# A change to a kernel

A Trainium2 kernel in raw Bass. Each change is traced through the code before it is run; then its result is given, and at the end why.

## The kernel

This version passes the check below.

~~~python
from contextlib import ExitStack
import numpy as np
import concourse.bass as bass
from concourse import mybir
P = 128
QUAD = 32
TILES_PER_PAIR = 2
CHUNK = 4
GROUP = 4
GROUPS_PER_UNIT = 16
def dlrm_tower(nc, table, dense, ids, W1, b1, W2, b2, W3, out):
    fp32, int32 = mybir.dt.float32, mybir.dt.int32
    ALU, ACT = mybir.AluOpType, mybir.ActivationFunctionType
    B, F = ids.shape
    D = dense.shape[1]
    N1, N2 = W2.shape
    V = F + 1
    KT = -(-F // 4)
    last_rows = (F - 4 * (KT - 1)) * QUAD
    PAIRS = B // (P * TILES_PER_PAIR)
    NS = P * TILES_PER_PAIR
    UNITS = P // (GROUP * GROUPS_PER_UNIT)
    CHUNKS = -(-V // CHUNK)
    C1, C2 = N1 // P, N2 // P
    first_pair_row = D + F
    last_dense_row = first_pair_row + F * (F - 1) // 2
    DMA = 16
    evacs = [(CHUNKS + 1) // 2, CHUNKS // 2]
    with ExitStack() as ctx:
        def sb(name, shape, dt=fp32):
            return ctx.enter_context(nc.sbuf_tensor(name, shape, dt))
        def sem(name):
            return ctx.enter_context(nc.semaphore(name))
        ids_sb = sb("ids_sb", [P, TILES_PER_PAIR, F], int32)
        rows = sb("rows", [P, TILES_PER_PAIR, V, D])
        vecs_t = sb("vecs_t", [D, TILES_PER_PAIR, P, QUAD])
        dense_t = sb("dense_t", [D, NS])
        dots = sb("dots", [P, KT, NS])
        h1 = sb("h1", [P, C1, NS])
        h2 = sb("h2", [P, C2, NS])
        y = sb("y", [1, B])
        w_dots = sb("w_dots", [P, KT, N1])
        w_dense = sb("w_dense", [D, 2, N1])
        w2 = sb("w2", [P, C1, N2])
        w3 = sb("w3", [P, C2])
        bias1 = sb("bias1", [P, C1])
        bias2 = sb("bias2", [P, C2])
        ident = sb("ident", [P, P])
        chunk_ps = [ctx.enter_context(nc.psum_tensor(f"chunk_ps{b}", [P, CHUNK, P], fp32)) for b in range(2)]
        gram_ps = ctx.enter_context(nc.psum_tensor("gram_ps", [P, GROUPS_PER_UNIT, P], fp32))
        mlp_ps = [ctx.enter_context(nc.psum_tensor(f"mlp_ps{b}", [P, 2, NS], fp32)) for b in range(2)]
        ids_landed = [sem(f"ids_landed{h}") for h in range(TILES_PER_PAIR)]
        dense_landed = [sem(f"dense_landed{h}") for h in range(TILES_PER_PAIR)]
        rows_landed = [sem(f"rows_landed{h}") for h in range(TILES_PER_PAIR)]
        gathers_begun = sem("gathers_begun")
        weights_landed = sem("weights_landed")
        w_dots_zeroed = sem("w_dots_zeroed")
        w_dense_landed = sem("w_dense_landed")
        w_dense_summed = sem("w_dense_summed")
        ident_zeroed = sem("ident_zeroed")
        ident_ready = sem("ident_ready")
        pads_zeroed = sem("pads_zeroed")
        transposed = [sem(f"transposed{b}") for b in range(2)]
        chunk_moved = [sem(f"chunk_moved{b}") for b in range(2)]
        gram_ready = sem("gram_ready")
        dots_moved = [sem(f"dots_moved{e}") for e in range(2)]
        layer1_ready = [sem(f"layer1_ready{b}") for b in range(2)]
        h1_ready = [sem(f"h1_ready{b}") for b in range(2)]
        layer2_ready = [sem(f"layer2_ready{b}") for b in range(2)]
        h2_ready = [sem(f"h2_ready{b}") for b in range(2)]
        y_ps_ready = sem("y_ps_ready")
        y_moved = sem("y_moved")
        out_written = sem("out_written")
        ids_of = ids.rearrange("(i h p) f -> i h p f", h=TILES_PER_PAIR, p=P)
        dense_of = dense.rearrange("(i h p) d -> i h p d", h=TILES_PER_PAIR, p=P)
        def slot_used(i, h):
            return (i * TILES_PER_PAIR + h - TILES_PER_PAIR + 1) * evacs[0]
        def move_chunk(engine_copy, b, c, h):
            n = min(CHUNK, V - CHUNK * c)
            if c == CHUNKS - 1:
                engine_copy(dense_t[:, h * P:(h + 1) * P], chunk_ps[b][:, n - 1, :])
            return engine_copy(vecs_t[:, h, :, CHUNK * c:CHUNK * c + n].rearrange("d s v -> d v s"),
                               chunk_ps[b][:, 0:n, :])
        def move_dots(engine_copy, blocks, h, u):
            at = h * P + u * GROUP * GROUPS_PER_UNIT
            for s in blocks:
                for q in range(4):
                    n = len(range(q, F, 4))
                    last = engine_copy(
                        dots[q * QUAD:(q + 1) * QUAD, 0:n, at + s:at + GROUP * GROUPS_PER_UNIT:GROUP]
                        .rearrange("f k g -> f g k"),
                        gram_ps[s * QUAD:(s + 1) * QUAD, :, s * F + q:(s + 1) * F:4])
            return last
        block = ctx.enter_context(nc.Block())
        @block.sync
        def _(sp):
            for h in range(TILES_PER_PAIR):
                sp.dma_start(ids_sb[:, h, :], ids_of[0, h]).then_inc(ids_landed[h], DMA)
                sp.dma_start(rows[:, h, F, :], dense_of[0, h]).then_inc(dense_landed[h], DMA)
            with sp.Fori(1, PAIRS) as i:
                for h in range(TILES_PER_PAIR):
                    sp.wait_ge(rows_landed[h], i * (F * DMA))
                    sp.dma_start(ids_sb[:, h, :], ids_of[bass.ds(i, 1), h].rearrange("o p f -> (o p) f")).then_inc(ids_landed[h], DMA)
                    sp.wait_ge(transposed[0], slot_used(i, h))
                    sp.dma_start(rows[:, h, F, :], dense_of[bass.ds(i, 1), h].rearrange("o p d -> (o p) d")).then_inc(dense_landed[h], DMA)
            sp.wait_ge(y_moved, PAIRS)
            sp.dma_start(out.rearrange("b o -> o b"), y[:], allow_slow_non_contiguous=True).then_inc(out_written, DMA)
            sp.wait_ge(out_written, DMA)
        @block.gpsimd
        def _(pool):
            nc.gpsimd.memset(ident[:], 0.0).then_inc(ident_zeroed, 1)
            pool.wait_ge(ident_zeroed, 1)
            nc.gpsimd.affine_select(out=ident[:], in_=ident[:], compare_op=ALU.not_equal, fill=1.0,
                                    base=0, pattern=[[-1, P]], channel_multiplier=1).then_inc(ident_ready, 1)
            def gather(h):
                for f in range(F):
                    nc.gpsimd.indirect_dma_start(
                        out=rows[:, h, f, :], out_offset=None, in_=table[f],
                        in_offset=bass.IndirectOffsetOnAxis(ap=ids_sb[:, h, f:f + 1], axis=0),
                    ).then_inc(rows_landed[h], DMA)
            for h in range(TILES_PER_PAIR):
                pool.wait_ge(ids_landed[h], DMA)
                gather(h)
            with pool.Fori(1, PAIRS) as i:
                for h in range(TILES_PER_PAIR):
                    pool.wait_ge(ids_landed[h], (i + 1) * DMA)
                    pool.wait_ge(transposed[0], slot_used(i, h))
                    pool.sem_inc(gathers_begun, 1)
                    gather(h)
        @block.scalar
        def _(act):
            def copy(out_ap, in_ap):
                return nc.scalar.activation(out_ap, in_ap, ACT.Copy)
            act.dma_start(w_dense[:, 0, :], W1[0:D, :]).then_inc(w_dense_landed, DMA)
            act.dma_start(w_dense[:, 1, :], W1[last_dense_row:last_dense_row + D, :]).then_inc(w_dense_landed, DMA)
            act.dma_start(w2[:], W2.rearrange("(c p) n -> p c n", p=P)).then_inc(weights_landed, DMA)
            act.dma_start(w3[:], W3.rearrange("(c p) o -> p (c o)", p=P), allow_slow_non_contiguous=True).then_inc(weights_landed, DMA)
            act.dma_start(bias1[:], b1.rearrange("(c p) -> p c", p=P), allow_slow_non_contiguous=True).then_inc(weights_landed, DMA)
            act.dma_start(bias2[:], b2.rearrange("(c p) -> p c", p=P), allow_slow_non_contiguous=True).then_inc(weights_landed, DMA)
            act.wait_ge(w_dots_zeroed, 1)
            row = first_pair_row
            for g in range(F - 1):
                at, n = (g % 4) * QUAD, F - 1 - g
                act.dma_start(w_dots[at + g + 1:at + F, g // 4, :], W1[row:row + n, :]).then_inc(weights_landed, DMA)
                row += n
            for q in range(4):
                at, n = q * QUAD + F, len(range(q, F, 4))
                act.dma_start(w_dots[at:at + 1, 0:n, :],
                              W1[D + q:D + F:4, :].rearrange("(o k) n -> o k n", o=1)).then_inc(weights_landed, DMA)
            with act.Fori(0, PAIRS) as i:
                for h in range(TILES_PER_PAIR):
                    for c in range(1, CHUNKS, 2):
                        act.wait_ge(transposed[1], (i * TILES_PER_PAIR + h) * evacs[1] + c // 2 + 1)
                        move_chunk(copy, 1, c, h).then_inc(chunk_moved[1], 1)
                    for u in range(UNITS):
                        act.wait_ge(gram_ready, (i * TILES_PER_PAIR + h) * UNITS + u + 1)
                        move_dots(copy, (2, 3), h, u).then_inc(dots_moved[1], 1)
                act.wait_ge(layer1_ready[1], i + 1)
                for c in range(2, 4):
                    last = nc.scalar.activation(h1[:, c, :], mlp_ps[1][:, c - 2, :], ACT.Relu, bias=bias1[:, c:c + 1])
                last.then_inc(h1_ready[1], 1)
                act.wait_ge(layer2_ready[1], i + 1)
                nc.scalar.activation(h2[:, 1, :], mlp_ps[1][:, 0, :], ACT.Relu, bias=bias2[:, 1:2]).then_inc(h2_ready[1], 1)
        @block.vector
        def _(dve):
            nc.vector.memset(w_dots[:], 0.0).then_inc(w_dots_zeroed, 1)
            nc.vector.memset(vecs_t[:, :, :, V:QUAD], 0.0).then_inc(pads_zeroed, 1)
            dve.wait_ge(w_dense_landed, 2 * DMA)
            nc.vector.tensor_tensor(w_dense[:, 0, :], w_dense[:, 0, :], w_dense[:, 1, :], ALU.add).then_inc(w_dense_summed, 1)
            dve.wait_ge(weights_landed, (4 + F - 1 + 4) * DMA)
            with dve.Fori(0, PAIRS) as i:
                for h in range(TILES_PER_PAIR):
                    for c in range(0, CHUNKS, 2):
                        dve.wait_ge(transposed[0], (i * TILES_PER_PAIR + h) * evacs[0] + c // 2 + 1)
                        move_chunk(nc.vector.tensor_copy, 0, c, h).then_inc(chunk_moved[0], 1)
                    for u in range(UNITS):
                        dve.wait_ge(gram_ready, (i * TILES_PER_PAIR + h) * UNITS + u + 1)
                        move_dots(nc.vector.tensor_copy, (0, 1), h, u).then_inc(dots_moved[0], 1)
                dve.wait_ge(layer1_ready[0], i + 1)
                for c in range(2):
                    last = nc.vector.tensor_scalar(h1[:, c, :], mlp_ps[0][:, c, :], bias1[:, c:c + 1], 0.0, ALU.add, ALU.max)
                last.then_inc(h1_ready[0], 1)
                dve.wait_ge(layer2_ready[0], i + 1)
                nc.vector.tensor_scalar(h2[:, 0, :], mlp_ps[0][:, 0, :], bias2[:, 0:1], 0.0, ALU.add, ALU.max).then_inc(h2_ready[0], 1)
                dve.wait_ge(y_ps_ready, i + 1)
                nc.vector.tensor_scalar(y[:, bass.ds(i * NS, NS)], mlp_ps[0][0:1, 1, :], 1.0, None, ALU.mult).then_inc(y_moved, 1)
        @block.tensor
        def _(pe):
            pe.wait_ge(ident_ready, 1)
            pe.wait_ge(pads_zeroed, 1)
            pe.wait_ge(w_dense_summed, 1)
            pe.wait_ge(weights_landed, (4 + F - 1 + 4) * DMA)
            with pe.Fori(0, PAIRS) as i:
                for h in range(TILES_PER_PAIR):
                    tile = i * TILES_PER_PAIR + h
                    pe.wait_ge(rows_landed[h], (i + 1) * (F * DMA))
                    pe.wait_ge(dense_landed[h], (i + 1) * DMA)
                    for c in range(CHUNKS):
                        b = c % 2
                        if c >= 2:
                            pe.wait_ge(chunk_moved[b], tile * evacs[b] + c // 2)
                        for v in range(CHUNK * c, min(V, CHUNK * (c + 1))):
                            last = nc.tensor.transpose(chunk_ps[b][:, v - CHUNK * c, :], rows[:, h, v, :], ident[:])
                        last.then_inc(transposed[b], 1)
                    for b in range(2):
                        pe.wait_ge(chunk_moved[b], tile * evacs[b] + evacs[b])
                    for u in range(UNITS):
                        if (h, u) != (0, 0):
                            for e in range(2):
                                pe.wait_ge(dots_moved[e], tile * UNITS + u)
                        for n in range(GROUPS_PER_UNIT):
                            at = (u * GROUPS_PER_UNIT + n) * GROUP
                            last = nc.tensor.matmul(
                                gram_ps[:, n, 0:GROUP * F].rearrange("p (s g) -> p s g", s=GROUP),
                                vecs_t[:, h, at:at + GROUP, :].rearrange("d s v -> d (s v)"),
                                vecs_t[:, h, at:at + GROUP, 0:F], start=True, stop=True)
                        last.then_inc(gram_ready, 1)
                for e in range(2):
                    pe.wait_ge(dots_moved[e], (i + 1) * (TILES_PER_PAIR * UNITS))
                for c in range(C1):
                    to, cols = mlp_ps[c // 2][:, c % 2, :], slice(c * P, (c + 1) * P)
                    nc.tensor.matmul(to, w_dense[:, 0, cols], dense_t[:], start=True, stop=False)
                    for k in range(KT):
                        n = last_rows if k == KT - 1 else P
                        last = nc.tensor.matmul(to, w_dots[0:n, k, cols], dots[0:n, k, :], start=False, stop=(k == KT - 1))
                    if c % 2:
                        last.then_inc(layer1_ready[c // 2], 1)
                for b in range(2):
                    pe.wait_ge(h1_ready[b], i + 1)
                for m in range(C2):
                    for c in range(C1):
                        last = nc.tensor.matmul(mlp_ps[m][:, 0, :], w2[:, c, m * P:(m + 1) * P], h1[:, c, :],
                                                start=(c == 0), stop=(c == C1 - 1))
                    last.then_inc(layer2_ready[m], 1)
                for b in range(2):
                    pe.wait_ge(h2_ready[b], i + 1)
                for m in range(C2):
                    last = nc.tensor.matmul(mlp_ps[0][0:1, 1, :], w3[:, m:m + 1], h2[:, m, :],
                                            start=(m == 0), stop=(m == C2 - 1))
                last.then_inc(y_ps_ready, 1)
def kernel(**inputs):
    import concourse.bacc as bacc
    from concourse.bass_utils import run_bass_kernel_spmd
    nc = bacc.Bacc("TRN2", target_bir_lowering=False, num_devices=1)
    arrays, aps = {}, {}
    for name, a in inputs.items():
        a = np.ascontiguousarray(a)
        arrays[f"in_{name}"] = a
        aps[name] = nc.dram_tensor(f"in_{name}", a.shape, mybir.dt.from_np(a.dtype), kind="ExternalInput").ap()
    B, F = inputs["ids"].shape
    out = nc.dram_tensor("out_y", (B, 1), mybir.dt.float32, kind="ExternalOutput").ap()
    dlrm_tower(nc, [aps[f"tbl_{f}"] for f in range(F)], aps["r_dense_features"], aps["ids"],
               aps["W_top1"], aps["b_top1"], aps["W_top2"], aps["b_top2"], aps["W_top3"], out)
    return run_bass_kernel_spmd(nc, [arrays], core_ids=[0]).results[0]["out_y"]
~~~

## The check

Each version is built for the chip and then run in the instruction-level simulator with its race detector on. The run must end, and the outputs must be finite and agree with the reference within bounds. A version can fail by a data race, a semaphore race, a deadlock, NaN or inf, wrong values, a read of memory that it has not written, or a refusal by the build. The simulator fills memory that was never written with NaN and refuses most reads of bytes that still belong to an earlier tile.

## Change 1, to the kernel above

~~~diff
--- before.py
+++ after.py
@@ -4,12 +4,31 @@
 from concourse import mybir
 P = 128
 QUAD = 32
-TILES_PER_PAIR = 2
+TILES = 2
 CHUNK = 4
 GROUP = 4
 GROUPS_PER_UNIT = 16
-def dlrm_tower(nc, table, dense, ids, W1, b1, W2, b2, W3, out):
-    fp32, int32 = mybir.dt.float32, mybir.dt.int32
+ROWS_AT_MOST = 1024
+SLOTS = 4
+ON_CHIP = (9, 14, 15, 16, 24, 25)
+CHUNK_VECTORS = [[0, 1, 2, 3], [4, 5, 6, 7], [10, 11, 12, 13], [17, 18, 19, 20], [21, 22, 23], [8, 26]]
+DOT_BLOCKS = {0: (0,), 1: (1, 2, 3)}
+STEPS = [("transpose 0", 0), ("transpose 0", 1), ("layer 1", 0), ("look up", 0), ("transpose 0", 2), ("look up", 1),
+         ("layer 1", 1), ("look up", 2), ("transpose 0", 3), ("look up", 3), ("transpose 0", 4), ("layer 1", 2),
+         ("look up", 4), ("transpose 0", 5), ("look up", 5), ("gram", 0)] \
+    + [("transpose 1", n) for n in range(6)] \
+    + [("gram", 1), ("layer 1", 3), ("gram", 2), ("layer 2", 0), ("gram", 3), ("layer 3", 0)]
+DMA = 16
+def runs_of(vectors):
+    runs = []
+    for n, v in enumerate(vectors):
+        if runs and v == runs[-1][0] + runs[-1][1]:
+            runs[-1][1] += 1
+        else:
+            runs.append([v, 1, n])
+    return runs
+def dlrm_tower(nc, table, dense, ids, ids_t, W1, b1, W2, b2, W3, out):
+    fp32, fp32r, int32 = mybir.dt.float32, mybir.dt.float32r, mybir.dt.int32
     ALU, ACT = mybir.AluOpType, mybir.ActivationFunctionType
     B, F = ids.shape
     D = dense.shape[1]
@@ -17,25 +36,43 @@
     V = F + 1
     KT = -(-F // 4)
     last_rows = (F - 4 * (KT - 1)) * QUAD
-    PAIRS = B // (P * TILES_PER_PAIR)
-    NS = P * TILES_PER_PAIR
+    NS = P * TILES
+    PAIRS = B // NS
     UNITS = P // (GROUP * GROUPS_PER_UNIT)
-    CHUNKS = -(-V // CHUNK)
     C1, C2 = N1 // P, N2 // P
     first_pair_row = D + F
     last_dense_row = first_pair_row + F * (F - 1) // 2
-    DMA = 16
-    evacs = [(CHUNKS + 1) // 2, CHUNKS // 2]
+    WEIGHT_DMAS = 4 + (F - 1) + 4
+    gathered = [f for f in range(F) if f not in ON_CHIP]
+    sources = gathered + [F]
+    G, X = len(gathered), len(ON_CHIP)
+    TR = table[ON_CHIP[0]].shape[0]
+    M = ROWS_AT_MOST // P
+    TP = TR // M
+    assert all(table[f].shape[0] == TR for f in ON_CHIP) and TP * M == TR
+    CHUNKS = len(CHUNK_VECTORS)
+    assert sorted(sum(CHUNK_VECTORS, [])) == sources
+    fills = [step for step in STEPS if step[0] in ("look up", "transpose 0", "transpose 1")]
+    PER_BANK = len(fills) // 2
+    assert len(fills) == X + 2 * CHUNKS == 2 * PER_BANK
+    def fill_no(kind, n):
+        at = fills.index((kind, n))
+        return at % 2, at // 2
     with ExitStack() as ctx:
         def sb(name, shape, dt=fp32):
             return ctx.enter_context(nc.sbuf_tensor(name, shape, dt))
         def sem(name):
             return ctx.enter_context(nc.semaphore(name))
-        ids_sb = sb("ids_sb", [P, TILES_PER_PAIR, F], int32)
-        rows = sb("rows", [P, TILES_PER_PAIR, V, D])
-        vecs_t = sb("vecs_t", [D, TILES_PER_PAIR, P, QUAD])
-        dense_t = sb("dense_t", [D, NS])
-        dots = sb("dots", [P, KT, NS])
+        ids_sb = sb("ids_sb", [P, SLOTS, F], int32)
+        rows = sb("rows", [P, SLOTS, len(sources), D])
+        ids_wide = sb("ids_wide", [TP, X, NS], int32)
+        row_id = sb("row_id", [TP, M], int32)
+        onehot = sb("onehot", [TP, 2, M, NS], fp32r)
+        table_hi = sb("table_hi", [TP, X, M, D], fp32r)
+        table_lo = sb("table_lo", [TP, X, M, D], fp32r)
+        vecs = sb("vecs", [D, NS, QUAD])
+        dense_t = sb("dense_t", [D, 2, NS])
+        dots = sb("dots", [P, 2, KT, NS])
         h1 = sb("h1", [P, C1, NS])
         h2 = sb("h2", [P, C2, NS])
         y = sb("y", [1, B])
@@ -46,63 +83,114 @@
         bias1 = sb("bias1", [P, C1])
         bias2 = sb("bias2", [P, C2])
         ident = sb("ident", [P, P])
-        chunk_ps = [ctx.enter_context(nc.psum_tensor(f"chunk_ps{b}", [P, CHUNK, P], fp32)) for b in range(2)]
+        staging = [dots[0:TP, 1, 0:M * D // NS, :], h1[0:TP, 0:M * D // NS, :]]
+        fill_ps = [ctx.enter_context(nc.psum_tensor(f"fill_ps{b}", [P, CHUNK, P], fp32)) for b in range(2)]
         gram_ps = ctx.enter_context(nc.psum_tensor("gram_ps", [P, GROUPS_PER_UNIT, P], fp32))
         mlp_ps = [ctx.enter_context(nc.psum_tensor(f"mlp_ps{b}", [P, 2, NS], fp32)) for b in range(2)]
-        ids_landed = [sem(f"ids_landed{h}") for h in range(TILES_PER_PAIR)]
-        dense_landed = [sem(f"dense_landed{h}") for h in range(TILES_PER_PAIR)]
-        rows_landed = [sem(f"rows_landed{h}") for h in range(TILES_PER_PAIR)]
+        looked_up = [fill_ps[b][:].rearrange("d v s -> d (v s)")[:, 0:NS] for b in range(2)]
+        ids_landed = [sem(f"ids_landed{s}") for s in range(SLOTS)]
+        dense_landed = [sem(f"dense_landed{s}") for s in range(SLOTS)]
+        rows_landed = [sem(f"rows_landed{s}") for s in range(SLOTS)]
         gathers_begun = sem("gathers_begun")
+        ids_wide_landed = sem("ids_wide_landed")
+        table_landed = [sem(f"table_landed{s}") for s in range(2)]
+        table_hi_ready = sem("table_hi_ready")
+        table_lo_ready = sem("table_lo_ready")
         weights_landed = sem("weights_landed")
         w_dots_zeroed = sem("w_dots_zeroed")
         w_dense_landed = sem("w_dense_landed")
         w_dense_summed = sem("w_dense_summed")
         ident_zeroed = sem("ident_zeroed")
         ident_ready = sem("ident_ready")
+        row_id_ready = sem("row_id_ready")
         pads_zeroed = sem("pads_zeroed")
-        transposed = [sem(f"transposed{b}") for b in range(2)]
-        chunk_moved = [sem(f"chunk_moved{b}") for b in range(2)]
+        onehot_ready = sem("onehot_ready")
+        filled = [sem(f"filled{b}") for b in range(2)]
+        moved = [sem(f"moved{b}") for b in range(2)]
         gram_ready = sem("gram_ready")
         dots_moved = [sem(f"dots_moved{e}") for e in range(2)]
-        layer1_ready = [sem(f"layer1_ready{b}") for b in range(2)]
-        h1_ready = [sem(f"h1_ready{b}") for b in range(2)]
-        layer2_ready = [sem(f"layer2_ready{b}") for b in range(2)]
-        h2_ready = [sem(f"h2_ready{b}") for b in range(2)]
+        layer1_ready = sem("layer1_ready")
+        h1_ready = sem("h1_ready")
+        layer2_ready = sem("layer2_ready")
+        h2_ready = sem("h2_ready")
         y_ps_ready = sem("y_ps_ready")
         y_moved = sem("y_moved")
         out_written = sem("out_written")
-        ids_of = ids.rearrange("(i h p) f -> i h p f", h=TILES_PER_PAIR, p=P)
-        dense_of = dense.rearrange("(i h p) d -> i h p d", h=TILES_PER_PAIR, p=P)
-        def slot_used(i, h):
-            return (i * TILES_PER_PAIR + h - TILES_PER_PAIR + 1) * evacs[0]
-        def move_chunk(engine_copy, b, c, h):
-            n = min(CHUNK, V - CHUNK * c)
-            if c == CHUNKS - 1:
-                engine_copy(dense_t[:, h * P:(h + 1) * P], chunk_ps[b][:, n - 1, :])
-            return engine_copy(vecs_t[:, h, :, CHUNK * c:CHUNK * c + n].rearrange("d s v -> d v s"),
-                               chunk_ps[b][:, 0:n, :])
-        def move_dots(engine_copy, blocks, h, u):
+        ids_of = ids.rearrange("(q s p) f -> q s p f", s=SLOTS, p=P)
+        dense_of = dense.rearrange("(q s p) d -> q s p d", s=SLOTS, p=P)
+        def run_pairs(engine, pair):
+            pair(0, 0, False)
+            pair(0, 1, True)
+            with engine.Fori(1, PAIRS // 2) as q:
+                for p in range(2):
+                    pair(q, p, True)
+        def before(q, p):
+            return (q, 0) if p else (q - 1, 1)
+        def move_fill(copy, b, kind, n, p):
+            if kind == "look up":
+                return copy(vecs[:, :, ON_CHIP[n]], looked_up[b])
+            h = int(kind[-1])
+            for f, m, at in runs_of(CHUNK_VECTORS[n]):
+                last = copy(vecs[:, h * P:(h + 1) * P, f:f + m].rearrange("d s v -> d v s"), fill_ps[b][:, at:at + m, :])
+                if f + m == V:
+                    last = copy(dense_t[:, p, h * P:(h + 1) * P], fill_ps[b][:, at + m - 1, :])
+            return last
+        def move_dots(copy, blocks, p, h, u):
             at = h * P + u * GROUP * GROUPS_PER_UNIT
             for s in blocks:
-                for q in range(4):
-                    n = len(range(q, F, 4))
-                    last = engine_copy(
-                        dots[q * QUAD:(q + 1) * QUAD, 0:n, at + s:at + GROUP * GROUPS_PER_UNIT:GROUP]
+                for r in range(4):
+                    n = len(range(r, F, 4))
+                    last = copy(
+                        dots[r * QUAD:(r + 1) * QUAD, p, 0:n, at + s:at + GROUP * GROUPS_PER_UNIT:GROUP]
                         .rearrange("f k g -> f g k"),
-                        gram_ps[s * QUAD:(s + 1) * QUAD, :, s * F + q:(s + 1) * F:4])
+                        gram_ps[s * QUAD:(s + 1) * QUAD, :, s * F + r:(s + 1) * F:4])
             return last
         block = ctx.enter_context(nc.Block())
         @block.sync
         def _(sp):
-            for h in range(TILES_PER_PAIR):
-                sp.dma_start(ids_sb[:, h, :], ids_of[0, h]).then_inc(ids_landed[h], DMA)
-                sp.dma_start(rows[:, h, F, :], dense_of[0, h]).then_inc(dense_landed[h], DMA)
-            with sp.Fori(1, PAIRS) as i:
-                for h in range(TILES_PER_PAIR):
-                    sp.wait_ge(rows_landed[h], i * (F * DMA))
-                    sp.dma_start(ids_sb[:, h, :], ids_of[bass.ds(i, 1), h].rearrange("o p f -> (o p) f")).then_inc(ids_landed[h], DMA)
-                    sp.wait_ge(transposed[0], slot_used(i, h))
-                    sp.dma_start(rows[:, h, F, :], dense_of[bass.ds(i, 1), h].rearrange("o p d -> (o p) d")).then_inc(dense_landed[h], DMA)
+            sp.dma_start(ids_sb[:, 0, :], ids_of[0, 0]).then_inc(ids_landed[0], DMA)
+            sp.dma_start(ids_wide[:], ids_t[:, 0:NS].partition_broadcast(TP)).then_inc(ids_wide_landed, DMA)
+            for x, f in enumerate(ON_CHIP):
+                if x >= 2:
+                    sp.wait_ge(table_lo_ready, x - 1)
+                sp.dma_start(staging[x % 2].rearrange("p a b -> p (a b)"),
+                             table[f].rearrange("(p m) d -> p (m d)", m=M)).then_inc(table_landed[x % 2], DMA)
+                if x < SLOTS:
+                    if x:
+                        sp.dma_start(ids_sb[:, x, :], ids_of[0, x]).then_inc(ids_landed[x], DMA)
+                    sp.dma_start(rows[:, x, G, :], dense_of[0, x]).then_inc(dense_landed[x], DMA)
+            sp.dma_start(w_dense[:, 0, :], W1[0:D, :]).then_inc(w_dense_landed, DMA)
+            sp.dma_start(w_dense[:, 1, :], W1[last_dense_row:last_dense_row + D, :]).then_inc(w_dense_landed, DMA)
+            sp.dma_start(w2[:], W2.rearrange("(c p) n -> p c n", p=P)).then_inc(weights_landed, DMA)
+            sp.dma_start(w3[:], W3.rearrange("(c p) o -> p (c o)", p=P), allow_slow_non_contiguous=True).then_inc(weights_landed, DMA)
+            sp.dma_start(bias1[:], b1.rearrange("(c p) -> p c", p=P), allow_slow_non_contiguous=True).then_inc(weights_landed, DMA)
+            sp.dma_start(bias2[:], b2.rearrange("(c p) -> p c", p=P), allow_slow_non_contiguous=True).then_inc(weights_landed, DMA)
+            sp.wait_ge(w_dots_zeroed, 1)
+            row = first_pair_row
+            for g in range(F - 1):
+                at, n = (g % 4) * QUAD, F - 1 - g
+                sp.dma_start(w_dots[at + g + 1:at + F, g // 4, :], W1[row:row + n, :]).then_inc(weights_landed, DMA)
+                row += n
+            for r in range(4):
+                at, n = r * QUAD + F, len(range(r, F, 4))
+                sp.dma_start(w_dots[at:at + 1, 0:n, :],
+                             W1[D + r:D + F:4, :].rearrange("(o k) n -> o k n", o=1)).then_inc(weights_landed, DMA)
+            def load_ids_wide(q, p):
+                sp.wait_ge(onehot_ready, (2 * q + p) * X)
+                at = (2 * q + p) * NS
+                source = ids_t[:, at:at + NS] if isinstance(q, int) else ids_t[:, bass.ds(at, NS)]
+                sp.dma_start(ids_wide[:], source.partition_broadcast(TP)).then_inc(ids_wide_landed, DMA)
+            load_ids_wide(0, 1)
+            with sp.Fori(1, PAIRS // 2) as q:
+                for p in range(2):
+                    load_ids_wide(q, p)
+                    for h in range(TILES):
+                        s = 2 * p + h
+                        sp.wait_ge(rows_landed[s], q * (G * DMA))
+                        sp.dma_start(ids_sb[:, s, :], ids_of[bass.ds(q, 1), s].rearrange("o p f -> (o p) f")).then_inc(ids_landed[s], DMA)
+                        b, no = fill_no(f"transpose {h}", CHUNKS - 1)
+                        sp.wait_ge(filled[b], (2 * (q - 1) + p) * PER_BANK + (no + 1))
+                        sp.dma_start(rows[:, s, G, :], dense_of[bass.ds(q, 1), s].rearrange("o p d -> (o p) d")).then_inc(dense_landed[s], DMA)
             sp.wait_ge(y_moved, PAIRS)
             sp.dma_start(out.rearrange("b o -> o b"), y[:], allow_slow_non_contiguous=True).then_inc(out_written, DMA)
             sp.wait_ge(out_written, DMA)
@@ -112,136 +200,197 @@
             pool.wait_ge(ident_zeroed, 1)
             nc.gpsimd.affine_select(out=ident[:], in_=ident[:], compare_op=ALU.not_equal, fill=1.0,
                                     base=0, pattern=[[-1, P]], channel_multiplier=1).then_inc(ident_ready, 1)
-            def gather(h):
-                for f in range(F):
+            nc.gpsimd.iota(row_id[:], pattern=[[1, M]], base=0, channel_multiplier=M).then_inc(row_id_ready, 1)
+            def gather(s):
+                for n, f in enumerate(gathered):
                     nc.gpsimd.indirect_dma_start(
-                        out=rows[:, h, f, :], out_offset=None, in_=table[f],
-                        in_offset=bass.IndirectOffsetOnAxis(ap=ids_sb[:, h, f:f + 1], axis=0),
-                    ).then_inc(rows_landed[h], DMA)
-            for h in range(TILES_PER_PAIR):
-                pool.wait_ge(ids_landed[h], DMA)
-                gather(h)
-            with pool.Fori(1, PAIRS) as i:
-                for h in range(TILES_PER_PAIR):
-                    pool.wait_ge(ids_landed[h], (i + 1) * DMA)
-                    pool.wait_ge(transposed[0], slot_used(i, h))
+                        out=rows[:, s, n, :], out_offset=None, in_=table[f],
+                        in_offset=bass.IndirectOffsetOnAxis(ap=ids_sb[:, s, f:f + 1], axis=0),
+                    ).then_inc(rows_landed[s], DMA)
+            for s in range(SLOTS):
+                pool.wait_ge(ids_landed[s], DMA)
+                gather(s)
+            with pool.Fori(1, PAIRS // 2) as q:
+                for s in range(SLOTS):
+                    pool.wait_ge(ids_landed[s], (q + 1) * DMA)
+                    b, no = fill_no(f"transpose {s % 2}", CHUNKS - 1)
+                    pool.wait_ge(filled[b], (2 * (q - 1) + s // 2) * PER_BANK + (no + 1))
                     pool.sem_inc(gathers_begun, 1)
-                    gather(h)
+                    gather(s)
         @block.scalar
         def _(act):
             def copy(out_ap, in_ap):
                 return nc.scalar.activation(out_ap, in_ap, ACT.Copy)
-            act.dma_start(w_dense[:, 0, :], W1[0:D, :]).then_inc(w_dense_landed, DMA)
-            act.dma_start(w_dense[:, 1, :], W1[last_dense_row:last_dense_row + D, :]).then_inc(w_dense_landed, DMA)
-            act.dma_start(w2[:], W2.rearrange("(c p) n -> p c n", p=P)).then_inc(weights_landed, DMA)
-            act.dma_start(w3[:], W3.rearrange("(c p) o -> p (c o)", p=P), allow_slow_non_contiguous=True).then_inc(weights_landed, DMA)
-            act.dma_start(bias1[:], b1.rearrange("(c p) -> p c", p=P), allow_slow_non_contiguous=True).then_inc(weights_landed, DMA)
-            act.dma_start(bias2[:], b2.rearrange("(c p) -> p c", p=P), allow_slow_non_contiguous=True).then_inc(weights_landed, DMA)
-            act.wait_ge(w_dots_zeroed, 1)
-            row = first_pair_row
-            for g in range(F - 1):
-                at, n = (g % 4) * QUAD, F - 1 - g
-                act.dma_start(w_dots[at + g + 1:at + F, g // 4, :], W1[row:row + n, :]).then_inc(weights_landed, DMA)
-                row += n
-            for q in range(4):
-                at, n = q * QUAD + F, len(range(q, F, 4))
-                act.dma_start(w_dots[at:at + 1, 0:n, :],
-                              W1[D + q:D + F:4, :].rearrange("(o k) n -> o k n", o=1)).then_inc(weights_landed, DMA)
-            with act.Fori(0, PAIRS) as i:
-                for h in range(TILES_PER_PAIR):
-                    for c in range(1, CHUNKS, 2):
-                        act.wait_ge(transposed[1], (i * TILES_PER_PAIR + h) * evacs[1] + c // 2 + 1)
-                        move_chunk(copy, 1, c, h).then_inc(chunk_moved[1], 1)
-                    for u in range(UNITS):
-                        act.wait_ge(gram_ready, (i * TILES_PER_PAIR + h) * UNITS + u + 1)
-                        move_dots(copy, (2, 3), h, u).then_inc(dots_moved[1], 1)
-                act.wait_ge(layer1_ready[1], i + 1)
-                for c in range(2, 4):
-                    last = nc.scalar.activation(h1[:, c, :], mlp_ps[1][:, c - 2, :], ACT.Relu, bias=bias1[:, c:c + 1])
-                last.then_inc(h1_ready[1], 1)
-                act.wait_ge(layer2_ready[1], i + 1)
-                nc.scalar.activation(h2[:, 1, :], mlp_ps[1][:, 0, :], ACT.Relu, bias=bias2[:, 1:2]).then_inc(h2_ready[1], 1)
+            def relu1(q, p, b):
+                act.wait_ge(layer1_ready, (2 * q + p) * 2 + (b + 1))
+                for c in (2 * b, 2 * b + 1):
+                    last = nc.scalar.activation(h1[:, c, :], mlp_ps[b][:, c % 2, :], ACT.Relu, bias=bias1[:, c:c + 1])
+                last.then_inc(h1_ready, 1)
+            def relu2(q, p):
+                act.wait_ge(layer2_ready, 2 * q + (p + 1))
+                for m in range(C2):
+                    last = nc.scalar.activation(h2[:, m, :], mlp_ps[m][:, 0, :], ACT.Relu, bias=bias2[:, m:m + 1])
+                last.then_inc(h2_ready, 1)
+            def pair(q, p, mlp):
+                for kind, n in STEPS:
+                    if (kind, n) in fills and fill_no(kind, n)[0] == 1:
+                        act.wait_ge(filled[1], (2 * q + p) * PER_BANK + (fill_no(kind, n)[1] + 1))
+                        move_fill(copy, 1, kind, n, p).then_inc(moved[1], 1)
+                    elif kind == "gram":
+                        act.wait_ge(gram_ready, (2 * q + p) * (TILES * UNITS) + (n + 1))
+                        move_dots(copy, DOT_BLOCKS[1], p, n // UNITS, n % UNITS).then_inc(dots_moved[1], 1)
+                    elif kind == "layer 1" and n % 2 and mlp:
+                        relu1(*before(q, p), n // 2)
+                    elif kind == "layer 2" and mlp:
+                        relu2(*before(q, p))
+            for x in range(X):
+                act.wait_ge(table_landed[x % 2], (x // 2 + 1) * DMA)
+                copy(table_hi[:, x].rearrange("p m d -> p (m d)"),
+                     staging[x % 2].rearrange("p a b -> p (a b)")).then_inc(table_hi_ready, 1)
+            act.wait_ge(weights_landed, WEIGHT_DMAS * DMA)
+            run_pairs(act, pair)
+            for b in range(2):
+                relu1(PAIRS // 2 - 1, 1, b)
+            relu2(PAIRS // 2 - 1, 1)
         @block.vector
         def _(dve):
+            def build_onehot(q, p, x):
+                if x >= 2:
+                    b, no = fill_no("look up", x - 2)
+                    dve.wait_ge(filled[b], (2 * q + p) * PER_BANK + (no + 1))
+                nc.vector.tensor_tensor(
+                    onehot[:, x % 2], ids_wide[:, x, :].unsqueeze(1).to_broadcast([TP, M, NS]),
+                    row_id[:].unsqueeze(2).to_broadcast([TP, M, NS]), ALU.is_equal).then_inc(onehot_ready, 1)
+            def move_y(q, p):
+                dve.wait_ge(y_ps_ready, 2 * q + (p + 1))
+                at = (2 * q + p) * NS
+                to = y[:, at:at + NS] if isinstance(q, int) else y[:, bass.ds(at, NS)]
+                nc.vector.tensor_scalar(to, mlp_ps[1][0:1, 1, :], 1.0, None, ALU.mult).then_inc(y_moved, 1)
+            def pair(q, p, mlp):
+                dve.wait_ge(ids_wide_landed, (2 * q + (p + 1)) * DMA)
+                for x in range(2):
+                    build_onehot(q, p, x)
+                for kind, n in STEPS:
+                    if (kind, n) in fills and fill_no(kind, n)[0] == 0:
+                        dve.wait_ge(filled[0], (2 * q + p) * PER_BANK + (fill_no(kind, n)[1] + 1))
+                        move_fill(nc.vector.tensor_copy, 0, kind, n, p).then_inc(moved[0], 1)
+                    elif kind == "gram":
+                        dve.wait_ge(gram_ready, (2 * q + p) * (TILES * UNITS) + (n + 1))
+                        move_dots(nc.vector.tensor_copy, DOT_BLOCKS[0], p, n // UNITS, n % UNITS).then_inc(dots_moved[0], 1)
+                    elif kind == "layer 3" and mlp:
+                        move_y(*before(q, p))
+                    if kind == "look up" and n + 2 < X:
+                        build_onehot(q, p, n + 2)
             nc.vector.memset(w_dots[:], 0.0).then_inc(w_dots_zeroed, 1)
-            nc.vector.memset(vecs_t[:, :, :, V:QUAD], 0.0).then_inc(pads_zeroed, 1)
+            nc.vector.memset(vecs[:, :, V:QUAD], 0.0).then_inc(pads_zeroed, 1)
+            for x in range(X):
+                dve.wait_ge(table_hi_ready, x + 1)
+                nc.vector.tensor_tensor(table_lo[:, x].rearrange("p m d -> p (m d)"),
+                                        staging[x % 2].rearrange("p a b -> p (a b)"),
+                                        table_hi[:, x].rearrange("p m d -> p (m d)").bitcast(fp32),
+                                        ALU.subtract).then_inc(table_lo_ready, 1)
             dve.wait_ge(w_dense_landed, 2 * DMA)
             nc.vector.tensor_tensor(w_dense[:, 0, :], w_dense[:, 0, :], w_dense[:, 1, :], ALU.add).then_inc(w_dense_summed, 1)
-            dve.wait_ge(weights_landed, (4 + F - 1 + 4) * DMA)
-            with dve.Fori(0, PAIRS) as i:
-                for h in range(TILES_PER_PAIR):
-                    for c in range(0, CHUNKS, 2):
-                        dve.wait_ge(transposed[0], (i * TILES_PER_PAIR + h) * evacs[0] + c // 2 + 1)
-                        move_chunk(nc.vector.tensor_copy, 0, c, h).then_inc(chunk_moved[0], 1)
-                    for u in range(UNITS):
-                        dve.wait_ge(gram_ready, (i * TILES_PER_PAIR + h) * UNITS + u + 1)
-                        move_dots(nc.vector.tensor_copy, (0, 1), h, u).then_inc(dots_moved[0], 1)
-                dve.wait_ge(layer1_ready[0], i + 1)
-                for c in range(2):
-                    last = nc.vector.tensor_scalar(h1[:, c, :], mlp_ps[0][:, c, :], bias1[:, c:c + 1], 0.0, ALU.add, ALU.max)
-                last.then_inc(h1_ready[0], 1)
-                dve.wait_ge(layer2_ready[0], i + 1)
-                nc.vector.tensor_scalar(h2[:, 0, :], mlp_ps[0][:, 0, :], bias2[:, 0:1], 0.0, ALU.add, ALU.max).then_inc(h2_ready[0], 1)
-                dve.wait_ge(y_ps_ready, i + 1)
-                nc.vector.tensor_scalar(y[:, bass.ds(i * NS, NS)], mlp_ps[0][0:1, 1, :], 1.0, None, ALU.mult).then_inc(y_moved, 1)
+            dve.wait_ge(row_id_ready, 1)
+            run_pairs(dve, pair)
+            move_y(PAIRS // 2 - 1, 1)
         @block.tensor
         def _(pe):
-            pe.wait_ge(ident_ready, 1)
-            pe.wait_ge(pads_zeroed, 1)
-            pe.wait_ge(w_dense_summed, 1)
-            pe.wait_ge(weights_landed, (4 + F - 1 + 4) * DMA)
-            with pe.Fori(0, PAIRS) as i:
-                for h in range(TILES_PER_PAIR):
-                    tile = i * TILES_PER_PAIR + h
-                    pe.wait_ge(rows_landed[h], (i + 1) * (F * DMA))
-                    pe.wait_ge(dense_landed[h], (i + 1) * DMA)
-                    for c in range(CHUNKS):
-                        b = c % 2
-                        if c >= 2:
-                            pe.wait_ge(chunk_moved[b], tile * evacs[b] + c // 2)
-                        for v in range(CHUNK * c, min(V, CHUNK * (c + 1))):
-                            last = nc.tensor.transpose(chunk_ps[b][:, v - CHUNK * c, :], rows[:, h, v, :], ident[:])
-                        last.then_inc(transposed[b], 1)
+            def wait_bank(q, p, b, no):
+                if not (isinstance(q, int) and p == 0 and no == 0):
+                    pe.wait_ge(moved[b], (2 * q + p) * PER_BANK + no)
+            def look_up(q, p, x):
+                b, no = fill_no("look up", x)
+                if isinstance(q, int) and p == 0:
+                    pe.wait_ge(table_lo_ready, x + 1)
+                pe.wait_ge(onehot_ready, (2 * q + p) * X + (x + 1))
+                wait_bank(q, p, b, no)
+                for m in range(M):
+                    for part in (table_hi, table_lo):
+                        last = nc.tensor.matmul(looked_up[b], part[:, x, m, :], onehot[:, x % 2, m, :],
+                                                start=(m == 0 and part is table_hi), stop=(m == M - 1 and part is table_lo))
+                last.then_inc(filled[b], 1)
+            def transpose(q, p, h, n):
+                b, no = fill_no(f"transpose {h}", n)
+                s = 2 * p + h
+                if n == 0:
+                    pe.wait_ge(rows_landed[s], (q + 1) * (G * DMA))
+                    pe.wait_ge(dense_landed[s], (q + 1) * DMA)
+                wait_bank(q, p, b, no)
+                for at, v in enumerate(CHUNK_VECTORS[n]):
+                    last = nc.tensor.transpose(fill_ps[b][:, at, :], rows[:, s, sources.index(v), :], ident[:])
+                last.then_inc(filled[b], 1)
+            def gram(q, p, n):
+                h, u = n // UNITS, n % UNITS
+                if u == 0:
                     for b in range(2):
-                        pe.wait_ge(chunk_moved[b], tile * evacs[b] + evacs[b])
-                    for u in range(UNITS):
-                        if (h, u) != (0, 0):
-                            for e in range(2):
-                                pe.wait_ge(dots_moved[e], tile * UNITS + u)
-                        for n in range(GROUPS_PER_UNIT):
-                            at = (u * GROUPS_PER_UNIT + n) * GROUP
-                            last = nc.tensor.matmul(
-                                gram_ps[:, n, 0:GROUP * F].rearrange("p (s g) -> p s g", s=GROUP),
-                                vecs_t[:, h, at:at + GROUP, :].rearrange("d s v -> d (s v)"),
-                                vecs_t[:, h, at:at + GROUP, 0:F], start=True, stop=True)
-                        last.then_inc(gram_ready, 1)
-                for e in range(2):
-                    pe.wait_ge(dots_moved[e], (i + 1) * (TILES_PER_PAIR * UNITS))
-                for c in range(C1):
-                    to, cols = mlp_ps[c // 2][:, c % 2, :], slice(c * P, (c + 1) * P)
-                    nc.tensor.matmul(to, w_dense[:, 0, cols], dense_t[:], start=True, stop=False)
-                    for k in range(KT):
-                        n = last_rows if k == KT - 1 else P
-                        last = nc.tensor.matmul(to, w_dots[0:n, k, cols], dots[0:n, k, :], start=False, stop=(k == KT - 1))
-                    if c % 2:
-                        last.then_inc(layer1_ready[c // 2], 1)
-                for b in range(2):
-                    pe.wait_ge(h1_ready[b], i + 1)
+                        no = max(fill_no(kind, m)[1] for kind, m in STEPS[:STEPS.index(("gram", n))]
+                                 if (kind, m) in fills and fill_no(kind, m)[0] == b)
+                        pe.wait_ge(moved[b], (2 * q + p) * PER_BANK + (no + 1))
+                if not (isinstance(q, int) and p == 0 and n == 0):
+                    for e in range(2):
+                        pe.wait_ge(dots_moved[e], (2 * q + p) * (TILES * UNITS) + n)
+                for g in range(GROUPS_PER_UNIT):
+                    at = h * P + (u * GROUPS_PER_UNIT + g) * GROUP
+                    last = nc.tensor.matmul(gram_ps[:, g, 0:GROUP * F].rearrange("p (s g) -> p s g", s=GROUP),
+                                            vecs[:, at:at + GROUP, :].rearrange("d s v -> d (s v)"),
+                                            vecs[:, at:at + GROUP, 0:F], start=True, stop=True)
+                last.then_inc(gram_ready, 1)
+            def layer1(q, p, c):
+                if c == 0:
+                    for e in range(2):
+                        pe.wait_ge(dots_moved[e], (2 * q + (p + 1)) * (TILES * UNITS))
+                to, cols = mlp_ps[c // 2][:, c % 2, :], slice(c * P, (c + 1) * P)
+                nc.tensor.matmul(to, w_dense[:, 0, cols], dense_t[:, p, :], start=True, stop=False)
+                for k in range(KT):
+                    n = last_rows if k == KT - 1 else P
+                    last = nc.tensor.matmul(to, w_dots[0:n, k, cols], dots[0:n, p, k, :], start=False, stop=(k == KT - 1))
+                if c % 2:
+                    last.then_inc(layer1_ready, 1)
+            def layer2(q, p):
+                pe.wait_ge(h1_ready, (2 * q + p) * 2 + 2)
                 for m in range(C2):
                     for c in range(C1):
                         last = nc.tensor.matmul(mlp_ps[m][:, 0, :], w2[:, c, m * P:(m + 1) * P], h1[:, c, :],
                                                 start=(c == 0), stop=(c == C1 - 1))
-                    last.then_inc(layer2_ready[m], 1)
-                for b in range(2):
-                    pe.wait_ge(h2_ready[b], i + 1)
+                last.then_inc(layer2_ready, 1)
+            def layer3(q, p):
+                pe.wait_ge(h2_ready, 2 * q + (p + 1))
                 for m in range(C2):
-                    last = nc.tensor.matmul(mlp_ps[0][0:1, 1, :], w3[:, m:m + 1], h2[:, m, :],
+                    last = nc.tensor.matmul(mlp_ps[1][0:1, 1, :], w3[:, m:m + 1], h2[:, m, :],
                                             start=(m == 0), stop=(m == C2 - 1))
                 last.then_inc(y_ps_ready, 1)
+            def pair(q, p, mlp):
+                if mlp and isinstance(q, int):
+                    pe.wait_ge(w_dense_summed, 1)
+                    pe.wait_ge(weights_landed, WEIGHT_DMAS * DMA)
+                for kind, n in STEPS:
+                    if kind == "look up":
+                        look_up(q, p, n)
+                    elif kind in ("transpose 0", "transpose 1"):
+                        transpose(q, p, int(kind[-1]), n)
+                    elif kind == "gram":
+                        gram(q, p, n)
+                    elif mlp:
+                        if kind == "layer 1":
+                            layer1(*before(q, p), n)
+                        elif kind == "layer 2":
+                            layer2(*before(q, p))
+                        elif kind == "layer 3":
+                            layer3(*before(q, p))
+            pe.wait_ge(ident_ready, 1)
+            pe.wait_ge(pads_zeroed, 1)
+            run_pairs(pe, pair)
+            pe.wait_ge(y_moved, PAIRS - 1)
+            for c in range(C1):
+                layer1(PAIRS // 2 - 1, 1, c)
+            layer2(PAIRS // 2 - 1, 1)
+            layer3(PAIRS // 2 - 1, 1)
 def kernel(**inputs):
     import concourse.bacc as bacc
     from concourse.bass_utils import run_bass_kernel_spmd
     nc = bacc.Bacc("TRN2", target_bir_lowering=False, num_devices=1)
+    inputs["ids_t"] = np.asarray(inputs["ids"]).T[list(ON_CHIP)]
     arrays, aps = {}, {}
     for name, a in inputs.items():
         a = np.ascontiguousarray(a)
@@ -249,6 +398,6 @@
         aps[name] = nc.dram_tensor(f"in_{name}", a.shape, mybir.dt.from_np(a.dtype), kind="ExternalInput").ap()
     B, F = inputs["ids"].shape
     out = nc.dram_tensor("out_y", (B, 1), mybir.dt.float32, kind="ExternalOutput").ap()
-    dlrm_tower(nc, [aps[f"tbl_{f}"] for f in range(F)], aps["r_dense_features"], aps["ids"],
+    dlrm_tower(nc, [aps[f"tbl_{f}"] for f in range(F)], aps["r_dense_features"], aps["ids"], aps["ids_t"],
                aps["W_top1"], aps["b_top1"], aps["W_top2"], aps["b_top2"], aps["W_top3"], out)
     return run_bass_kernel_spmd(nc, [arrays], core_ids=[0]).results[0]["out_y"]
~~~

### Trace

1. Hunks in order.
   - Constants: `ON_CHIP` (6 tables), `CHUNK_VECTORS`, `DOT_BLOCKS`, the `STEPS` schedule.
   - Buffers: `ids_sb`/`rows` get 4 slots. `ids_wide`, `row_id`, `onehot`, `table_hi` and `table_lo` are new. `vecs` holds one pair; `dense_t` and `dots` are doubled by `p`. `staging` aliases `dots[.., 1, ..]` and `h1`.
   - PSUM: `fill_ps` replaces `chunk_ps`.
   - Semaphores: `filled`, `moved`, `onehot_ready`, `table_*`; the layer semaphores become single.
   - Sync: loads tables, weights and `ids_wide`. Pool: iota, 20 gathers per slot.
   - Scalar: splits `table_hi`, moves bank 1, does both relus. Vector: `table_lo`, one-hots, bank 0, y.
   - Tensor: the MLP runs one pair late. Host: adds `ids_t`.

2. Shapes. The assert on `CHUNK_VECTORS` gives sources 0..26 without the six, so F=26, V=27, G=20. Lengths 4+4+4+4+3+2 = 21, as needed. M=8, TP=TR/8. `staging` uses 8*128/256 = 4 blocks of 256, within KT=7 for `dots` and C1=4 for `h1`.

3. Space, with N1=512, N2=256, D=128, in bytes per partition: ids_sb 416, rows 43008, ids_wide 6144, row_id 32, onehot 16384, table_hi and table_lo 49152, vecs 32768, dense_t 2048, dots 14336, h1 4096, h2 2048, w_dots 14336, w_dense 4096, w2 4096, ident 512, w3 and biases 32. The sum is 193504. The usable space is about 208 KiB, leaving about 19,300 for `y`, 4 bytes per sample. B is not printed; B=4096 takes 16384 and fits, 8192 would not. PSUM: 2 + 4 + 2 banks = 8, exactly full, as before.

4. Fill numbering. The 18 fills alternate banks. Bank 0: t0.0, lu0, lu1, t0.3, t0.4, t0.5, t1.0, t1.2, t1.4. Bank 1: t0.1, t0.2, lu2, lu3, lu4, lu5, t1.1, t1.3, t1.5. Nine each. `wait_bank` asks `moved[b] >= pair*9 + no`, which means the preceding fill of that bank is evacuated. Pair 0 no=0 skips, and pair 1 no=0 asks 9. Vector and Scalar take the same numbers. No bank is written before it is drained.

5. Setup of the tables. Does a staging reload overrun a reader? x=2 waits `table_lo_ready >= 1`; that subtract itself waited `table_hi_ready >= 1`, so both readers of slot 0 are finished. Landing semaphores are per slot, with one transfer in flight each. The later overwriters of staging are relu1 into `h1` and `move_dots` with p=1. Both follow PE work after `pe.wait_ge(table_lo_ready, x + 1)` up to 6. Ordered.

6. Operand legality of the look-up. `table_hi`, `table_lo` and `onehot` are declared and written as fp32r by compute engines; the subtract reads the high part through `.bitcast(fp32)`. Both matmul operands are then fp32r and the output is 256 fp32 columns in one bank. `row_id` = 8p+m matches `"(p m) d -> p (m d)"`, so exactly one one-hot entry fires for each id. Start is only on m=0 high, stop only on m=7 low; hi+lo restores the value closely. The Trainium skill does not say how fp32r rounds, but the low part corrects the high part.

7. `onehot` slots. Build x>=2 waits for look-up x-2 to be filled. Builds 0 and 1 of the next pair carry no such wait: could they overwrite slots read by look-ups 4 and 5? Vector has by then waited `filled[0]` for t1.0 and `gram_ready`, which PE raises after both; matmuls complete in program order. Closed.

8. `ids_wide` is single. `load_ids_wide` waits `onehot_ready >= pair*6`: 6 for pair 1, 12 for pair 2, so every build reading the old ids is done. Vector waits 16, 32, 48. Only one transfer is in flight on that semaphore.

9. Slots of `rows`. For q=1, s=0: Sync waits `rows_landed[0] >= 320`, then reloads ids; the dense row waits `filled[0] >= 6` (t0.5, last read of slot 0). For s=3: `filled[1] >= 9+9 = 18`, t1.5 of pair 1. Pool uses the same numbers. PE waits 640 and 32 before reading. The transposes of the tile all precede its n=5 on PE.

10. Does Sync stall in a cycle? At q=1, `load_ids_wide(1,1)` waits for all six builds of pair 2. Build 5 needs look-up 3, which needs t0.0..t0.3 of slot 0. That slot's ids and dense row were issued earlier in the same iteration, and Pool's slot 0 gather needs only the ids and `filled[0] >= 6`. `load_ids_wide(2,0)` likewise needs pair 3 builds, whose slots 2 and 3 were already requested. Progress holds.

11. `vecs` is single. Look-ups write both halves before gram 0, whose wait is `moved` up to no=5 on both banks. Then t1.x writes only half 1 while grams 0 and 1 read half 0. Gram 2 waits 9 per bank. The next pair's moves wait for `filled` increments issued after gram 3. The pad columns 27..31 are set once, behind `pads_zeroed`.

12. Gram and dots. Gram n waits `dots_moved[e] >= pair*4+n`. Vector reads quadrant 0 and Scalar quadrants 1 to 3, so shared banks never share a quadrant. `dots[p]` is rewritten two pairs later, after its layer 1 on PE. `dense_t` is covered by gram 2's `moved` wait before layer 1.

13. MLP banks. Layer 1 c=0,1 fill `mlp_ps[0]`, c=2,3 `mlp_ps[1]`; layer 2 waits both relus. Layer 3 waits `h2_ready` and writes `mlp_ps[1]`, which `move_y` reads. What orders that read before the next layer 1 c=2? No explicit `y_moved` wait is there inside the loop. Look-up 0 lies before `("layer 1", 2)` and waits `moved[0] >= pair*9+1`; Vector makes that move after `move_y` in its strict FIFO. c=0 and c=1 come earlier or without it, but use bank 0, drained by relu2 before layer 3. The tail uses `pe.wait_ge(y_moved, PAIRS - 1)`.

14. Engine orders. Scalar: gram 2 dots, relu2, gram 3 dots; PE: gram 2, layer 2, gram 3, layer 3. Vector reaches `move_y` after gram 3 dots. No wait points backward. The first MLP pair is (0,1), guarded by `w_dense_summed` and `weights_landed`; Scalar waits for weights before any bias read.

15. Weighing: no fault was followed to a failure. The riskiest new access is layer 1 c=2 over the bank that `move_y` reads; it is closed by `wait_bank` of look-up 0. The remaining doubts are the unseen batch size for `y` and builder treatment of fp32r and `partition_broadcast`. The forecast is that the version passes.

Verdict before the run: it passes the check (chance of passing: 80 in 100).

### Result

The version passed the check.

## Why change 1 passed

A near version failed with a data race:

~~~text
PsumBankConflict: PSUM bank conflict (core 0): PE WRITE(mlp_ps0) and the earlier DVE READ(mlp_ps0) both use PSUM bank 6, partitions 0-31, and nothing orders them: the earlier instruction is DVE instruction #76 and engine PE is only synchronized with DVE instructions through #75.
Prior Instruction I-1292 : DVE TensorScalarPtr wait:S[y_ps_ready]>=1 out=[dt.float32@y_set:[[2048, 1], [1, 256]]] in=[dt.float32@mlp_ps0_set+256:[[512, 1], [1, 256]], 1] op0=AluOpType.mult reverse0=False op1=AluOpType.bypass reverse1=False apply_transpose=False is_tensor_scalar_addr=False is_scalar_tensor_tensor=False is_tensor_tensor_scan=False negate_second_output=False  update:S[y_moved]++1
[cut]
~~~

From that version to this one:

~~~diff
--- before.py
+++ after.py
@@ -266,5 +266,5 @@
                 at = (2 * q + p) * NS
                 to = y[:, at:at + NS] if isinstance(q, int) else y[:, bass.ds(at, NS)]
-                nc.vector.tensor_scalar(to, mlp_ps[0][0:1, 1, :], 1.0, None, ALU.mult).then_inc(y_moved, 1)
+                nc.vector.tensor_scalar(to, mlp_ps[1][0:1, 1, :], 1.0, None, ALU.mult).then_inc(y_moved, 1)
             def pair(q, p, mlp):
                 dve.wait_ge(ids_wide_landed, (2 * q + (p + 1)) * DMA)
@@ -358,5 +358,5 @@
                 pe.wait_ge(h2_ready, 2 * q + (p + 1))
                 for m in range(C2):
-                    last = nc.tensor.matmul(mlp_ps[0][0:1, 1, :], w3[:, m:m + 1], h2[:, m, :],
+                    last = nc.tensor.matmul(mlp_ps[1][0:1, 1, :], w3[:, m:m + 1], h2[:, m, :],
                                             start=(m == 0), stop=(m == C2 - 1))
                 last.then_inc(y_ps_ready, 1)
@@ -382,4 +382,5 @@
             pe.wait_ge(pads_zeroed, 1)
             run_pairs(pe, pair)
+            pe.wait_ge(y_moved, PAIRS - 1)
             for c in range(C1):
                 layer1(PAIRS // 2 - 1, 1, c)
~~~

The weakest place is the row that `move_y` reads. Layer 3 writes it on PE, Vector reads it last in its pair, and the PE loop has no `y_moved` wait. The rule is in the message and in the Trainium skill's PSUM page: two engines on one bank and quadrant must be ordered, even at different columns.

In the near version the row sat in `mlp_ps[0]`. The next pair's `("layer 1", 0)` writes that bank before look-up 0. Its newest Vector-side wait is `dots_moved`, for the gram 3 moves that stand just before `move_y`. This fits "only synchronized with DVE instructions through #75", with `move_y` as #76. The PE instruction is not named; likely it is layer 1, c=0, in `pair(1, 0)`.

Here the row sits in `mlp_ps[1]`, first rewritten by `("layer 1", 2)`, after look-up 0. That look-up's `wait_bank` asks `moved[0] >= pair*9 + 1`, and Vector gives that move after `move_y`. Its `onehot_ready` wait orders it too. The tail has no look-up, so it needs `pe.wait_ge(y_moved, PAIRS - 1)`.

In the passing kernel `mlp_ps[0]` was safe: layer 1 waited for the same pair's `dots_moved`, which Vector raised after the previous y move.

On a chip. No chip run of this version is shown, and a pass in the simulator leaves that open.

The trace in hindsight. The forecast was right. Step 13 decided it: it named the y row, look-up 0's wait and the tail wait. One clause there is false: "c=0 and c=1 come earlier or without it". In `STEPS`, `("layer 1", 1)` stands after both look-ups 0 and 1; only c=0 comes before look-up 0. The finding stands, since both write `mlp_ps[0]`, which no longer holds y. The step also leaves out that look-up 0's `onehot_ready` wait gives the same order.

Step 3 left B open. The message prints a row step of 2048 for `y_set`, so `y` takes 8192 bytes and the sum is 201696 of about 212,800. The pass settles that the builder takes the fp32r operands and `partition_broadcast`; step 6's accuracy is within the check's bounds.

To carry over. When a layer is delayed into the next pair's schedule, check for each PSUM bank that the first rewrite in the new order follows a wait on the last read's own increment, or on that of a compute instruction the reader's engine runs after that read; check the tail outside the loop separately.
